# A change to a kernel

A Trainium2 kernel in raw Bass. Each change is traced through the code before it is run; then its result is given, and at the end why.

## The inputs

From the reference program:

~~~python
kernel_name = 'mk_macaron_d2_jaxref_r8_ffe9b1'
~~~

The reference program's inputs, by name, type and shape:

~~~text
L0_attn_x: float32 [4, 1024, 128]
L0_attn_W_in: float32 [128, 1056]
L0_attn_A_log: float32 [32]
L0_attn_dt_bias: float32 [32]
L0_attn_B_norm_bias: float32 [1, 64]
L0_attn_C_norm_bias: float32 [1, 64]
L0_attn_W_out: float32 [256, 128]
L0_ffn_Wg: float32 [128, 8]
L0_ffn_bg: float32 [8]
L0_ffn_W1: float32 [8, 128, 512]
L0_ffn_b1: float32 [8, 512]
L0_ffn_W2: float32 [8, 512, 128]
L0_ffn_b2: float32 [8, 128]
L1_attn_Wq: float32 [128, 128]
L1_attn_bq: float32 [128]
L1_attn_Wk: float32 [128, 128]
L1_attn_bk: float32 [128]
L1_attn_Wv: float32 [128, 128]
L1_attn_bv: float32 [128]
L1_attn_Wo: float32 [128, 128]
L1_attn_bo: float32 [128]
L1_ffn_base_w: float32 [128, 128]
L1_ffn_base_b: float32 [128]
L1_ffn_gate_w: float32 [10, 128]
L1_ffn_lora_A: float32 [8, 16, 128]
L1_ffn_lora_B: float32 [8, 128, 16]
~~~

## The kernel

This version passes the check below. Parts that the changes do not touch are left out, as marked.

~~~python
from contextlib import ExitStack
import numpy as np
import concourse.bass as bass
from concourse import mybir
ALU = mybir.AluOpType
ACT = mybir.ActivationFunctionType
F32 = mybir.dt.float32
F16 = mybir.dt.float16
I32 = mybir.dt.int32
AX_X = mybir.AxisListType.X
P = 128
D = 128
# ... lines 13 to 30 left out
class Core:
# ... lines 32 to 77 left out
    def count(self, t, counted=None):
        tile = bass.ds(t, 1)
        self.nc.vector.bn_stats(flat(self.stats[:, tile, :]), flat(self.x[:, tile, :])).then_inc(counted or self.tiles_counted, 1)
# ... lines 81 to 110 left out
def flat(ap):
    return ap.rearrange("p a b -> p (a b)")
def select_top2(nc, chain, logits, both, left, eq, key, top, order, E, left_ready):
# ... lines 114 to 125 left out
    chain.link(v.scalar_tensor_tensor(flat(logits), flat(both), -1e30, flat(logits), ALU.mult, ALU.add))
# ... lines 127 to 184 left out
        self.core, nc = core, core.nc
# ... lines 186 to 222 left out
class Preparation:
    def __init__(self, core, ctx, w):
        self.core, self.w = core, w
# ... lines 226 to 240 left out
        self.ps = ctx.enter_context(nc.psum_tensor("prep_ps", [P, 512], F32))
# ... lines 242 to 265 left out
    def act_bias(self, act):
        act.wait_ge(self.b_turned, 1)
        self.nc.scalar.copy(self.w.b1T[:], self.ps[:, 0:self.w.E * self.w.HC]).then_inc(self.b_ready, 1)
# ... lines 269 to 311 left out
    def act_halves(self, act, ps):
# ... lines 313 to 316 left out
        for i in range(2 * self.w.E + 2):
# ... lines 318 to 320 left out
            if i >= 2:
                act.wait_ge(self.low_made, i - 1)
                s.copy(self.chunk(i - 2)[3], ps[:, i % 2, :]).then_inc(self.low_ready, 1)
# ... lines 324 to 333 left out
def moe_ffn(core, tag, w, combine, after=None):
# ... lines 335 to 346 left out
    with ExitStack() as ctx:
# ... lines 348 to 354 left out
        with ExitStack() as rctx:
# ... lines 356 to 358 left out
            yT = rsb("yT", [P, 2, GROUP * P])
# ... lines 360 to 407 left out
            with nc.Block(no_gpsimd_drain=True) as block:
# ... lines 409 to 444 left out
                def _(dve):
# ... lines 446 to 483 left out
                    link(v.scalar_tensor_tensor(flat(logits[:]), flat(mine[:, 0]), -1e30, flat(logits[:]), ALU.mult, ALU.add))
# ... lines 485 to 490 left out
                    link(v.tensor_tensor_scan(flat(runs[:]), flat(go_on[:]), flat(both[:]), 0.0, ALU.mult, ALU.add))
                    v.tensor_copy(last16[:], runs[:, :, TILES - 1:TILES].rearrange("p e t -> p (e t)")).then_inc(last_ready, 1)
                    link(v.tensor_tensor(flat(both[:]), flat(runs[:]), flat(both[:]), ALU.subtract))
# ... lines 494 to 538 left out
                def _(pe):
# ... lines 540 to 546 left out
                    def score(g):
# ... lines 548 to 550 left out
                        for j in range(GROUP):
                            ins = t.matmul(ps_l[:, g % 2, j * E:(j + 1) * E], yT[:, g % 2, j * P:(j + 1) * P], w.wg[:],
# ... lines 553 to 588 left out
                def _(act):
# ... lines 590 to 597 left out
                    for g in range(GROUPS):
                        act.wait_ge(y_ready, g + 1)
                        s.copy(y16[:, g * GROUP:(g + 1) * GROUP, 0, :], y[:, g % YR]).then_inc(high_ready, 1)
# ... lines 601 to 603 left out
                        s.copy(yT[:, g % 2, :], ps_y[:, g % 2, :]).then_inc(yT_ready, 1)
# ... lines 605 to 624 left out
        with ExitStack() as ectx:
# ... lines 626 to 644 left out
            with nc.Block(no_gpsimd_drain=True) as block:
# ... lines 646 to 656 left out
                def _(pe):
# ... lines 658 to 668 left out
                    def first_layer(i):
                        pe.wait_ge(ygT_ready, i + 1)
                        e = bass.ds(owners[i], 1)
                        for c in range(HC):
# ... lines 673 to 677 left out
                            t.matmul(o, flat(high), ygT[:, i % 2, 0], start=True, stop=False)
                            t.matmul(o, flat(high), ygT[:, i % 2, 1], start=False, stop=False)
                            ins = t.matmul(o, flat(low), ygT[:, i % 2, 0], start=False, stop=True)
# ... lines 681 to 710 left out
                def _(act):
                    s.copy(ident16[:], core.ident[:]).then_inc(ident_ready, 1)
                    s.activation(core.warm[:], core.minus_half[:, 0:1], ACT.Gelu).then_inc(core.passed, 1)
                    owners = load_owners(act)
                    def copy_turned(i):
# ... lines 716 to 718 left out
                        s.copy(ygT[:, i % 2].rearrange("p n k -> p (n k)"), ps_t[:, i % 2, 0:2 * BLK]).then_inc(ygT_ready, 1)
# ... lines 720 to 787 left out
class Uses:
    GAP = 0.1
    def __init__(self, banks, full, free, streams):
# ... lines 791 to 793 left out
        read, at, moved = [0.0] * len(banks), {name: 0 for name in streams}, {name: 0.0 for name in streams}
        while at:
# ... lines 796 to 800 left out
            if when[name] < read[b]:
                moved[name] += read[b] - when[name] + 1e-5 * (1 + list(streams).index(name))
# ... lines 803 to 806 left out
            read[b] = start + done + moved[name] + self.GAP
# ... lines 808 to 824 left out
    def wait(self, eng, key):
        n, b = divmod(self.place[key], len(self.banks))
        eng.wait_ge(self.full[b], n + 1)
        return self.banks[b]
    def read(self, ins, key):
        ins.then_inc(self.free[self.place[key] % len(self.banks)], 1)
    def wait_read(self, eng, key):
        n, b = divmod(self.place[key], len(self.banks))
        eng.wait_ge(self.free[b], n + 1)
# ... lines 834 to 892 left out
def ssm(core, tag, weights, combine):
    core.next_stage()
    nc = core.nc
    NT, H, N, R, PD = BATCH_TILES, 32, 64, 2, 8
# ... lines 897 to 903 left out
    v, s_, t_, g_ = nc.vector, nc.scalar, nc.tensor, nc.gpsimd
    with ExitStack() as ctx:
# ... lines 906 to 910 left out
        yT = sb("yT", [P, NT * P])
# ... lines 912 to 943 left out
        S = {n: sem(n) for n in names}
# ... lines 945 to 970 left out
        uses = Uses([ring[:, i, :] for i in range(4)], [sem(f"full{i}") for i in range(4)], [sem(f"free{i}") for i in range(4)], streams)
# ... lines 972 to 995 left out
        with nc.Block(no_gpsimd_drain=True) as block:
            @block.tensor
            def _(pe):
                def project(g):
# ... lines 1000 to 1005 left out
                    for j in range(GROUP):
# ... lines 1007 to 1010 left out
                        uses.written(t_.matmul(ps[:, 0:RAW], yT[:, tile_columns(g % 2 * GROUP + j)], win[:, DI + XR:DP],
                                               start=True, stop=True), ("g", g, j))
                def widen(g):
                    for k, step in widths(g):
                        yield step
                        ps = uses.take(pe, ("x", g, k))
                        for i, j in enumerate([k] if k < 4 else [2 * (k - 4), 2 * (k - 4) + 1]):
                            w = win[:, 0:512] if k < 4 else win[:, 512:768]
                            ins = t_.matmul(ps if k < 4 else ps[:, i * 256:(i + 1) * 256], yT[:, tile_columns(g % 2 * GROUP + j)], w,
                                            start=True, stop=True)
                        uses.written(ins, ("x", g, k))
                def coefficients(b):
# ... lines 1023 to 1037 left out
                    t_.matmul(ps[:, 0:256], sums[:, 5, :], flat(sm["thm"][:]), start=True, stop=False, skip_group_check=True)
                    uses.written(t_.matmul(ps[:, H:256], sums[:, 7, :], flat(sm["thx"][:, 0:NT - 1]), start=False, stop=True,
# ... lines 1040 to 1043 left out
                    vn = flat(sm["vn"][:])
# ... lines 1045 to 1095 left out
                def levels(n):
# ... lines 1097 to 1123 left out
                    t_.matmul(ps_o[2][:, DI:], flat(bct[:, n % 2, 1:2, :]), state[:, n % 2, :], start=True, stop=True,
# ... lines 1125 to 1145 left out
            def _(act):
                def project(g):
# ... lines 1148 to 1153 left out
                    for j in range(GROUP):
                        n = slice(g * GROUP + j, g * GROUP + j + 1)
                        ins = s_.activation(y[:, j, :], core.x[:, g * GROUP + j, :], ACT.Identity, bias=core.tmp1[:, n], scale=core.rstd[:, n])
# ... lines 1157 to 1161 left out
                    uses.read(s_.copy(yT[:, h * GROUP * P:(h + 1) * GROUP * P], ps), ("g", g, "y"))
                    for j in range(GROUP):
# ... lines 1164 to 1167 left out
                        uses.read(s_.copy(raw[:, h * GROUP + j, :], ps[:, 0:RAW]), ("g", g, j))
# ... lines 1169 to 1173 left out
                    s_.activation(scratch[:].rearrange("p (t c) -> p t c", t=GROUP), raw[:, tiles, 0:3 * N], ACT.Square).then_inc(S["squared"], 1)
                def widen(g):
                    base = slots(g).start
                    for k, step in widths(g):
# ... lines 1178 to 1181 left out
                        if k < 4:
                            ins = s_.activation(zx[:, base + k, 0:512], ps, ACT.Silu)
                        else:
                            two = slice(base + 2 * (k - 4), base + 2 * (k - 4) + 2)
                            ins = s_.activation(zx[:, two, 512:768], ps.rearrange("p (t c) -> p t c", t=2), ACT.Silu)
                        uses.read(ins, ("x", g, k))
                def coefficients(b):
                    yield 1.6
                    act.wait_ge(S["dt_in_ready"], b + 1)
                    s_.activation(sm["e"][:], sm["u"][:], ACT.Exp).then_inc(S["dt_exp"], 1)
                    if b == 0:
                        act.wait_ge(weights.loaded, weights.LOADS)
                        s_.activation(A_b[:], A_b[:], ACT.Exp).then_inc(S["A_ready"], 1)
                    act.wait_ge(S["lam_in_ready"], b + 1)
                    s_.activation(sm["el"][:], sm["lam"][:], ACT.Exp, scale=-1.0).then_inc(S["lam_exp"], 1)
                    yield 2.4
                    act.wait_ge(S["dt_exp"], b + 1)
                    s_.activation(sm["u"][:], sm["e"][:], ACT.Ln, bias=1.0).then_inc(S["ln_done"], 1)
                    act.wait_ge(S["lam_exp"], b + 1)
                    s_.activation(sm["el"][:], sm["el"][:], ACT.Ln, bias=1.0).then_inc(S["el_done"], 1)
                    yield 5.3
                    act.wait_ge(S["ss_ready"], b + 1)
                    s_.activation(rs[:], ss[:], ACT.Ln).then_inc(S["rs_ready"], 1)
                    yield 7
                    act.wait_ge(S["el_done"], b + 1)
                    s_.activation(sm["lam"][:], sm["el"][:], ACT.Exp, scale=-1.0).then_inc(S["lam_done"], 1)
                    act.wait_ge(S["rs_ready"], 2 * b + 1)
                    s_.activation(rs[:], rs[:], ACT.Exp, scale=-0.5).then_inc(S["rs_ready"], 1)
                    act.wait_ge(S["rs_ready"], 2 * b + 2)
                    def scale_keys(h):
                        for t in range(h * GROUP, (h + 1) * GROUP):
                            for j in range(3):
                                bc = raw[:, t, j * N:(j + 1) * N]
                                ins = s_.mul(bc, bc, rs[:, t * 3 + j:t * 3 + j + 1])
                        ins.then_inc(S["bc_scaled"], 1)
                    def decays(n):
# ... lines 1218 to 1221 left out
                        if k0 == 0:
                            s_.activation(flat(sm["leafx"][:, n * GROUP:(n + 1) * GROUP]), ps[:, 0:P], ACT.Exp,
                                          scale=-1.0).then_inc(S["leafx_ready"], 1)
                        uses.read(s_.activation(outp[:, slots(g), k0:k0 + 4].rearrange("p t k h -> p k t h"),
# ... lines 1226 to 1233 left out
                    s_.activation(sm["sin"][:], sm["ang"][:], ACT.Sin).then_inc(S["sin_ready"], 1)
                    s_.activation(sm["cos"][:], sm["ang"][:], ACT.Sin, scale=0.5).then_inc(S["sin_ready"], 1)
                    act.wait_ge(S["sin_ready"], 4 * b + 2)
                    s_.activation(sm["cos"][:], sm["cos"][:], ACT.Square).then_inc(S["sin_ready"], 1)
                    act.wait_ge(S["sin_ready"], 4 * b + 3)
                    s_.activation(sm["cos"][:], sm["cos"][:], ACT.Copy, bias=1.0, scale=-2.0).then_inc(S["sin_ready"], 1)
                    yield 23
                    scale_keys(1)
                def copy_turned(n):
# ... lines 1243 to 1246 left out
                    uses.read(s_.copy(bct[:, n % 2].rearrange("p j t -> p (j t)"), ps[:, 0:2 * P]), ("t", n))
                def far_levels(n):
# ... lines 1249 to 1252 left out
                    s_.copy(far[0:96, n % 2], ps_s[0:96, n % 2, :, BLOCK:]).then_inc(S["far_ready"], 1)
                def square(n):
# ... lines 1255 to 1260 left out
                    s_.activation(usq[:], u[:, n % 2, :], ACT.Square, accum_out=uss[:, n % 2:n % 2 + 1]).then_inc(S["uss_ready"], 1)
                def turn_out(n):
# ... lines 1263 to 1266 left out
                    uses.read(s_.copy(uT[:, n % 2].rearrange("p i t -> p (i t)"), ps[:, 0:2 * P]), ("u", n))
# ... lines 1268 to 1328 left out
            def _(dve):
# ... lines 1330 to 1349 left out
                def coefficients(b):
# ... lines 1351 to 1381 left out
                    chain.link(v.tensor_scalar(flat(c["turn"]), ps[:, 0:256], 1.0 / TWO_PI, ROUND_MAGIC, ALU.mult, ALU.add))
                    chain.link(v.tensor_scalar(c["turn"], c["turn"], ROUND_MAGIC, None, ALU.subtract))
                    uses.read(v.scalar_tensor_tensor(flat(c["ang"]), flat(c["turn"]), -TWO_PI_HI, ps[:, 0:256], ALU.mult, ALU.add), ("c", b, "ang"))
# ... lines 1385 to 1389 left out
                    chain.link(v.tensor_tensor(flat(c["w"]), flat(c["g"]), ps[:, 0:256], ALU.add))
                    dve.wait_ge(S["leafx_ready"], 2 * b + 2)
                    for h in range(2):
# ... lines 1393 to 1401 left out
                        if h:
                            uses.read(ins, ("c", b, "vn"))
# ... lines 1404 to 1468 left out
                def states(n):
# ... lines 1470 to 1485 left out
                    if i:
                        uses.read(v.tensor_tensor(then, then, ps[:, 0:DI], ALU.add), ("st", n))
                    else:
                        if n:
                            dve.wait_ge(S["o_done"], 3 * n)
                        uses.read(v.tensor_copy(then, ps[:, 0:DI]), ("st", n))
# ... lines 1492 to 1511 left out
                def finish(n):
# ... lines 1513 to 1516 left out
                    uses.read(v.scalar_tensor_tensor(xt, ps[:, 0:D], urs[:, n % 2:n % 2 + 1], xt, ALU.mult, ALU.add), ("r", n))
# ... lines 1518 to 1609 left out
def layer1(core, tag, a, out, weights, combine):
# ... lines 1611 to 1619 left out
    PSLOTS = 14
    v, s_, t_, g_ = nc.vector, nc.scalar, nc.tensor, nc.gpsimd
    cut = Scores()
    NW = len(cut.works)
    with ExitStack() as ctx:
        def sb(name, shape, dt=F32):
            return ctx.enter_context(nc.sbuf_tensor(f"{tag}_{name}", shape, dt))
        def sem(name):
            return core.stage_sem(f"{tag}_{name}")
        ident16 = sb("ident16", [P, P], F16)
        wcat, lB, wqkv, wo, base_b, bias, order, tri = (weights.wcat, weights.lB, weights.wqkv, weights.wo, weights.base_b,
                                                        weights.bias, weights.order, weights.tri)
        T4 = GROUP * D
        y = [sb(f"y{i}", [P, GROUP, D]) for i in range(3)]
        yT = [sb(f"yT{i}", [P, T4]) for i in range(3)]
        z, zw, zwT = ([sb(f"{n}{i}", [P, GROUP, D]) for i in range(2)] for n in ("z", "zw", "zwT"))
        logits, left, eq, key, both = ([sb(f"{n}{i}", [P, GROUP, E]) for i in range(2)] for n in ("logits", "left", "eq", "key", "both"))
        te = [sb(f"te{i}", [P, GROUP, ET]) for i in range(2)]
        top, some = ([sb(f"{n}{i}", [P, GROUP]) for i in range(2)] for n in ("top", "some"))
        qk = sb("qk", [P, 2, GROUP, 2 * D])
        sq = sb("sq", [P, GROUP, 2 * D])
        ss, rn, rt = (sb(n, [P, GROUP * 2 * NH]) for n in ("ss", "rn", "rt"))
        split = sb("split", [P, GROUP, 2, NH, SPLIT, DK], F16)
        qkT = sb("qkT", [P, 2, HG, 2, TIME], F16)
        V = sb("V", [P, 2, BATCH_TILES, HG, HG, VW])
        vs = sb("vs", [P, 2, BATCH_TILES, HG, VP])
        probs = sb("probs", [P, PSLOTS, 2, 512])
        oTs = sb("oTs", [P, H])
        rec = sb("rec", [P, GROUP * HG])
        O = sb("O", [P, 2, GROUP, D])
        oT = sb("oT", [P, T4])
        bank = ctx.enter_context(nc.psum_tensor(f"{tag}_ps", [P, 5, 512], F32))
        bank2 = ctx.enter_context(nc.psum_tensor(f"{tag}_ps2", [P, 3, 512], F32))
        ps_s = [bank[:, 0:2, :], bank[:, 2:4, :]]
        ps_o = bank[:, 4, :]
        names = ("dve_chain pool_chain act_chain const_ready zeroed counted0 counted1 counted2 rstd0 rstd1 rstd2 y0 y1 y2 left0 left1 "
                 "exp0 exp1 zw0 zw1 base0 base1 z0 z1 x1 x2 x3 qk_taken v_taken squared ss_ready norm_ready qn_ready hi_ready split_ready "
                 "s_done e_done m_done pv_done v_staged oT_read o_done projected stored logits0 logits1 rec_ready").split()
        S = {n: sem(n) for n in names}
        def group(g):
            return slice(g * GROUP, (g + 1) * GROUP)
        BEGIN = 70
        M = [BEGIN + cut.first_work(g) for g in range(GROUPS)] + [BEGIN + NW]
        L1_AT = [0, 15] + [M[g] - (76 if g % 2 else 94) for g in range(2, GROUPS)]
        P_AT = [L1_AT[g] + 29 for g in range(GROUPS)]
        LAST_GATHER = [BEGIN + cut.last_work[s, len(cut.of(s)) - 1] + 2.6 for s in range(cut.steps)]
        E_AT = [LAST_GATHER[4 * g + 3] + 6 for g in range(GROUPS)]
        L2_AT = [E_AT[g] + 9 for g in range(GROUPS)]
        W_AT = -12
        streams = {"w": (W_AT, [(("w", 0), 0, 2), (("w", 1), 0.5, 2.5)])}
        streams |= {("o", s): (LAST_GATHER[s], [(("o", s), 3, 5)]) for s in range(cut.steps)}
        for g in range(GROUPS):
            for i, at in enumerate((L1_AT, L2_AT)):
                streams[i, g] = at[g], [((i, g, "y"), 6, 8), ((i, g, "base"), 10, 12), ((i, g, "z"), 10.8, 12.8),
                                        ((i, g, "gate"), 11.6, 13.4), ((i, g, "zw"), 21, 23), ((i, g, "moe"), 25, 27)]
            streams["p", g] = P_AT[g], [(("p", g, "y"), 6, 8), (("p", g, "qk0"), 10, 12), (("p", g, "qk1"), 10.8, 12.8), (("p", g, "v"), 11.6, 13.6)] + \
                [(("p", g, j), 32 + 1.2 * j, 34 + 1.2 * j) for j in range(GROUP)]
            streams["e", g] = E_AT[g], [(("e", g, "o"), 1, 3), (("e", g, "out"), 5, 7)]
        uses = Uses([bank2[:, i, :] for i in range(3)], [sem(f"full{i}") for i in range(3)], [sem(f"free{i}") for i in range(3)], streams)
        with nc.Block(no_gpsimd_drain=True) as block:
            @block.tensor
            def _(pe):
                def turn(key, src):
                    ps = uses.take(pe, key)
                    for j in range(GROUP):
                        ins = t_.transpose(ps[:, j * P:(j + 1) * P], src[:, j, :], core.ident[:])
                    uses.written(ins, key)
                def multiply(key, srcT, w, width):
                    ps = uses.take(pe, key)
                    for j in range(GROUP):
                        ins = t_.matmul(ps[:, j * width:(j + 1) * width], srcT[:, j * P:(j + 1) * P], w, start=True, stop=True)
                    uses.written(ins, key)
                def lora(i, g):
                    yield 6
                    pe.wait_ge(S[f"y{2 * i}"], g + 1)
                    turn((i, g, "y"), y[2 * i])
                    yield 10
                    uses.wait_read(pe, (i, g, "y"))
                    multiply((i, g, "base"), yT[2 * i], wcat[:, 0:D], D)
                    yield 10.8
                    multiply((i, g, "z"), yT[2 * i], wcat[:, D:2 * D], D)
                    yield 11.6
                    multiply((i, g, "gate"), yT[2 * i], wcat[:, 2 * D:2 * D + E], E)
                    yield 21
                    pe.wait_ge(S[f"zw{i}"], g + 1)
                    turn((i, g, "zw"), zw[i])
                    yield 25
                    uses.wait_read(pe, (i, g, "zw"))
                    multiply((i, g, "moe"), flat(zwT[i][:]), lB[:], D)
                def heads(g):
                    yield 6
                    pe.wait_ge(S["y1"], g + 1)
                    turn(("p", g, "y"), y[1])
                    yield 10
                    uses.wait_read(pe, ("p", g, "y"))
                    for n in range(2):
                        ps = uses.take(pe, ("p", g, ("qk0", "qk1")[n]))
                        for j in range(2):
                            ins = t_.matmul(ps[:, j * 2 * D:(j + 1) * 2 * D], yT[1][:, (2 * n + j) * P:(2 * n + j + 1) * P], wqkv[:, 0:2 * D],
                                            start=True, stop=True)
                        uses.written(ins, ("p", g, ("qk0", "qk1")[n]))
                        yield (10.8, 11.6)[n]
                    multiply(("p", g, "v"), yT[1], wqkv[:, 2 * D:3 * D], D)
                    yield 32
                    pe.wait_ge(S["split_ready"], g + 1)
                    for j in range(GROUP):
                        yield 32 + 1.2 * j
                        ps = uses.take(pe, ("p", g, j)).bitcast(F16)
                        for n in range(2 * HG):
                            ins = t_.transpose(ps[:, n * P:(n + 1) * P],
                                               split[:, j, n // HG, n % HG * HG:n % HG * HG + HG].rearrange("p h x d -> p (h x d)"), ident16[:])
                        uses.written(ins, ("p", g, j))
                def scores():
                    for w, (s, visits) in enumerate(cut.works):
                        yield BEGIN + w - 1.1
                        g, hg, b = s // 4, s % 4, s // 8
                        if s % 4 == 0 and w == cut.first_work(g):
                            uses.wait_read(pe, ("p", g, GROUP - 1))
                            uses.wait_read(pe, ("p", g, GROUP - 2))
                        if w >= 2:
                            pe.wait_ge(S["e_done"], cut.exps_done[w - 2])
                        for part in range(2):
                            for i, (f, h) in enumerate(visits):
                                r = slice(h * 32, h * 32 + 32)
                                for kb, q0, width, at in cut.of(s)[f][part:part + 1]:
                                    ins = t_.matmul(ps_s[w % 2][:, i, at:at + width], qkT[r, b % 2, hg, 1, kb * P:(kb + 1) * P],
                                                    qkT[r, b % 2, hg, 0, q0:q0 + width], start=True, stop=True, skip_group_check=True)
                        ins.then_inc(S["s_done"], 1)
                def gathers():
                    for s in range(cut.steps):
                        NF = len(cut.of(s))
                        for f in range(NF):
                            w = cut.last_work[s, f]
                            yield max(BEGIN + w + 2.6, LAST_GATHER[s - 1] + 2.2 if s and f == 0 else 0)
                            pe.wait_ge(S["e_done"], cut.exps_done[w])
                            pe.wait_ge(S["m_done"], cut.masks_done[w])
                            if f == 0:
                                pe.wait_ge(S["v_staged"], s + 1)
                                if s:
                                    pe.wait_ge(S["oT_read"], s)
                            for kb, q0, width, at in cut.of(s)[f]:
                                for h in range(HG):
                                    n, i = cut.where[s, f, h]
                                    ins = t_.matmul(ps_o[VP * h:VP * h + VP, q0 % H:q0 % H + width], vs[:, s % 2, kb, h, :],
                                                    probs[:, n % PSLOTS, i, at:at + width],
                                                    start=(f == 0), stop=(f == NF - 1), skip_group_check=True)
                            ins.then_inc(S["pv_done"], 1)
                def turn_sums():
                    for s in range(cut.steps):
                        yield uses.at(("o", s), 3)
                        pe.wait_ge(S["oT_read"], s + 1)
                        ps = uses.take(pe, ("o", s))
                        for j in range(GROUP):
                            ins = t_.transpose(ps[:, j * P:(j + 1) * P], oTs[:, j * P:(j + 1) * P], core.ident[:])
                        uses.written(ins, ("o", s))
                def project(g):
                    yield 1
                    pe.wait_ge(S["o_done"], 4 * g + 4)
                    turn(("e", g, "o"), O[:, g % 2])
                    yield 5
                    uses.wait_read(pe, ("e", g, "o"))
                    multiply(("e", g, "out"), oT, wo[:], D)
                def turn_weights():
                    pe.wait_ge(weights.loaded, weights.LOADS)
                    for half in range(2):
                        yield 0.5 * half
                        ps = uses.take(pe, ("w", half))
                        for n, (src, k, _) in enumerate(weights.turns[4 * half:4 * half + 4]):
                            ins = t_.transpose(ps[:, n * P:n * P + k], src, core.ident[0:k, 0:k])
                        uses.written(ins, ("w", half))
                    yield 12
                    uses.wait_read(pe, ("w", 0))
                    uses.wait_read(pe, ("w", 1))
                pe.wait_ge(S["const_ready"], 1)
                interleave([(0, uses.moving("w", turn_weights())), (0, scores()), (0, gathers()), (0, turn_sums())] +
                           [(0, uses.moving(("e", g), project(g))) for g in range(GROUPS)] +
                           [(0, uses.moving(("p", g), heads(g))) for g in range(GROUPS)] +
                           [(0, uses.moving((i, g), lora(i, g))) for i in range(2) for g in range(GROUPS)])
# ... lines 1798 to 1813 stand in the diff
                        act.wait_ge(S[f"left{i}"], 2 * g)
                    uses.read(s_.copy(flat(logits[i][:]), ps[:, 0:GROUP * E]), (i, g, "gate"))
                    yield 16.8
# ... lines 1817 to 1827 stand in the diff
                        act.wait_ge(S["ss_ready"], g)
                    s_.activation(sq[:], qk[:, g % 2], ACT.Square).then_inc(S["squared"], 1)
                    yield 19
                    act.wait_ge(S["ss_ready"], g + 1)
                    if g:
                        act.wait_ge(S["qn_ready"], g)
                    s_.activation(rn[:], ss[:], ACT.Ln).then_inc(S["act_chain"], 1)
                    act.wait_ge(S["act_chain"], g + 1)
                    s_.activation(rn[:], rn[:], ACT.Exp, scale=-0.5).then_inc(S["norm_ready"], 1)
                    for j in range(GROUP):
                        yield 33.8 + 1.2 * j, ("p", g, j)
                        b, at = g // 2, (g % 2 * GROUP + j) * P
                        ps = uses.wait(act, ("p", g, j)).bitcast(F16)
                        uses.read(s_.copy(qkT[:, b % 2, :, :, at:at + P].rearrange("p g n c -> p n g c"),
                                          ps.rearrange("p (n g c) -> p n g c", n=2, g=HG)), ("p", g, j))
                def exps():
                    for w, (s, visits) in enumerate(cut.works):
                        yield BEGIN + w
                        act.wait_ge(S["s_done"], w + 1)
                        if w >= PSLOTS:
                            before, read = cut.works[w - PSLOTS]
                            act.wait_ge(S["pv_done"], cut.flushes[before, read[-1][0]])
                        for i, n, width in cut.runs[w]:
                            s_.activation(probs[:, w % PSLOTS, i:i + n, 0:width], ps_s[w % 2][:, i:i + n, 0:width], ACT.Exp,
                                          scale=SCALE / (UNIT * UNIT)).then_inc(S["e_done"], 1)
                def project(g):
                    yield 3, ("e", g, "o")
                    ps = uses.wait(act, ("e", g, "o"))
                    if g:
                        uses.wait(act, ("e", g - 1, "out"))
                    uses.read(s_.copy(oT[:], ps), ("e", g, "o"))
                def turn_weights():
                    for half in range(2):
                        yield 1.8 + 0.5 * half, ("w", half)
                        ps = uses.wait(act, ("w", half))
                        for n, (_, k, dst) in enumerate(weights.turns[4 * half:4 * half + 4]):
                            ins = s_.copy(dst, ps[:, n * P:n * P + k])
                        uses.read(ins, ("w", half))
                s_.preload_act_table_set("natural_log_exp_and_others")
                interleave([(0, uses.moving("w", turn_weights())), (0, exps())] +
                           [(0, uses.moving(("e", g), project(g))) for g in range(GROUPS)] +
                           [(0, uses.moving(("p", g), heads(g))) for g in range(GROUPS)] +
                           [(0, uses.moving((i, g), lora(i, g))) for i in range(2) for g in range(GROUPS)])
            @block.gpsimd
            def _(pool):
                chain = Chain(pool, S["pool_chain"])
                def norm(i, g):
                    yield 0
                    if i:
                        pool.wait_ge(S[f"counted{i}"], g + 1)
                    else:
                        pool.wait_ge(combine.counted, (g + 1) * GROUP)
                    ts = group(g)
                    even, odd = core.stats[:, ts, 1], core.stats[:, ts, 4]
                    half, var, mean = core.tmp1[:, ts], core.tmp2[:, ts], core.mean[:, ts]
                    g_.tensor_tensor(half, even, odd, ALU.subtract).then_inc(chain.sem, 1)
                    g_.tensor_tensor(mean, even, odd, ALU.add).then_inc(chain.sem, 1)
                    chain.n += 2
                    chain.link(g_.tensor_tensor(var, core.stats[:, ts, 2], core.stats[:, ts, 5], ALU.add))
                    chain.link(g_.tensor_tensor(half, half, half, ALU.mult))
                    g_.tensor_scalar(mean, mean, 0.5, None, ALU.mult).then_inc(chain.sem, 1)
                    g_.tensor_scalar(half, half, 0.25, None, ALU.mult).then_inc(chain.sem, 1)
                    chain.n += 2
                    pool.wait_ge(chain.sem, chain.n)
                    yield 1.5
                    chain.link(g_.tensor_scalar(var, var, 1.0 / D, LN_EPS, ALU.mult, ALU.add))
                    chain.link(g_.tensor_tensor(var, var, half, ALU.add))
                    g_.tensor_tensor(core.rstd[:, ts], var, core.minus_half[:, 0:GROUP], ALU.pow).then_inc(S[f"rstd{i}"], 1)
                def heads(g):
                    yield 23
                    pool.wait_ge(S["qn_ready"], g + 1)
                    if g:
                        uses.wait(pool, ("p", g - 1, GROUP - 1))
                        uses.wait(pool, ("p", g - 1, GROUP - 2))
                    for n in range(2):
                        qn = qk[:, g % 2].rearrange("p j (n h d) -> p j n h d", n=2, d=DK)[:, :, n]
                        for m in range(2):
                            g_.tensor_copy(split[:, :, n, :, m if n == 0 else 2 * m, :], qn).then_inc(S["hi_ready"], 1)
                            yield 23.7 + 1.4 * n + 0.7 * m
                def values():
                    for s in range(cut.steps):
                        g, hg, b = s // 4, s % 4, s // 8
                        yield M[0] - 3 if s == 0 else (LAST_GATHER[s - 2] + 2.4 if s >= 2 else M[0] - 2.5) if s % 4 else max(
                            LAST_GATHER[s - 2] + 2.4, uses.at(("p", g), 15.6))
                        if hg == 0:
                            pool.wait_ge(S["v_taken"], g + 1)
                        if s >= 2:
                            pool.wait_ge(S["pv_done"], cut.flushes[s - 2, len(cut.of(s - 2)) - 1])
                        nt = GROUP * (g % 2 + 1)
                        g_.tensor_copy(vs[:, s % 2, 0:nt, :, 0:VW], V[:, b % 2, 0:nt, hg]).then_inc(S["v_staged"], 1)
                def masks():
                    for w, (s, visits) in enumerate(cut.works):
                        yield BEGIN + w + 1.2
                        if cut.masks[w]:
                            pool.wait_ge(S["e_done"], cut.exps_done[w])
                        for i, n, at, _ in cut.masks[w]:
                            p = probs[:, w % PSLOTS, i:i + n, at:at + P]
                            g_.affine_select(p, p, [[0, n], [1, P]], ALU.is_ge, 0.0, base=0, channel_multiplier=-1).then_inc(S["m_done"], 1)
                g_.memset(vs[:], 0.0).then_inc(S["zeroed"], 1)
                pool.wait_ge(S["zeroed"], 1)
                def fetch(g):
                    for j in range(GROUP):
                        yield 4 * j if g >= 2 else j
                        tile = g * GROUP + j
                        if tile >= GRING:
                            pool.wait_ge(combine.x_added, 2 * (tile - GRING) + 2)
                        combine.fetch_row(tile, 0)
                        yield 4 * j + 2 if g >= 2 else j
                        combine.fetch_row(tile, 1)
                interleave([(0, masks()), (0, values())] + [(L1_AT[g] - (9 if g < 2 else 23), fetch(g)) for g in range(GROUPS)] + [(0, uses.moving(("p", g), heads(g))) for g in range(GROUPS)] +
                           [(at[g], norm(i, g)) for i, at in enumerate((L1_AT, P_AT, L2_AT)) for g in range(GROUPS)])
                core.clear(pool)
            @block.vector
            def _(dve):
                chain = Chain(dve, S["dve_chain"])
                shape = [P, GROUP, E]
                def normalize(i, g):
                    dve.wait_ge(S[f"rstd{i}"], g + 1)
                    for j in range(GROUP):
                        ins = core.normalize(y[i][:, j, :], g * GROUP + j)
                    ins.then_inc(S[f"y{i}"], 1)
                def count(i, g):
                    for j in range(GROUP):
                        tile = slice(g * GROUP + j, g * GROUP + j + 1)
                        ins = v.bn_stats(flat(core.stats[:, tile, :]), flat(core.x[:, tile, :]))
                    ins.then_inc(S[f"counted{i}"], 1)
                def lora(i, g):
                    lg, lf, e, k, bo, tp = logits[i][:], left[i][:], eq[i][:], key[i][:], both[i][:], top[i][:]
                    xg = core.x[:, group(g), :]
                    top_b = tp.unsqueeze(2).broadcast_to(shape)
                    def pick():
                        chain.link(v.tensor_reduce(tp, lg, AX_X, ALU.max))
                        chain.link(v.tensor_tensor(e, lg, top_b, ALU.is_equal))
                        chain.link(v.tensor_tensor(k, e, order[:].unsqueeze(1).broadcast_to(shape), ALU.mult))
                    yield 4
# ... lines 1963 to 1973 stand in the diff
                    v.tensor_tensor(lf, lg, top_b, ALU.subtract).then_inc(S[f"left{i}"], 1)
                    dve.wait_ge(S[f"left{i}"], 2 * g + 1)
                    chain.link(v.tensor_reduce(tp, k, AX_X, ALU.max))
                    chain.link(v.tensor_tensor(bo, k, top_b, ALU.is_equal))
                    yield 16
                    chain.link(v.scalar_tensor_tensor(flat(lg), flat(bo), -1e30, flat(lg), ALU.mult, ALU.add))
                    pick()
                    chain.link(v.tensor_reduce(tp, k, AX_X, ALU.max))
                    v.tensor_tensor(k, k, top_b, ALU.is_equal).then_inc(S[f"left{i}"], 1)
                    dve.wait_ge(S[f"left{i}"], 2 * g + 2)
                    yield 18.4
                    chain.link(v.tensor_tensor(bo, bo, k, ALU.add))
                    dve.wait_ge(S[f"exp{i}"], g + 1)
                    chain.link(v.tensor_tensor(te[i][:], lf[:, :, 0:ET], bo[:, :, 0:ET], ALU.mult))
                    chain.link(v.tensor_reduce(tp, te[i][:], AX_X, ALU.add))
                    chain.link(v.scalar_tensor_tensor(some[i][:], tp, 0.0, tp, ALU.is_equal, ALU.add))
                    chain.link(v.reciprocal(tp, some[i][:]))
                    chain.link(v.tensor_tensor(te[i][:], te[i][:], tp.unsqueeze(2).broadcast_to([P, GROUP, ET]), ALU.mult))
                    yield 19.2
                    uses.wait_read(dve, (i, g, "z"))
                    if g:
                        uses.wait(dve, (i, g - 1, "zw"))
                    v.tensor_tensor(zw[i][:].rearrange("p j (e r) -> p (j e) r", e=ET), z[i][:].rearrange("p j (e r) -> p (j e) r", e=ET),
                                    te[i][:].rearrange("p j e -> p (j e)").unsqueeze(2).broadcast_to([P, GROUP * ET, RANK]),
                                    ALU.mult).then_inc(S[f"zw{i}"], 1)
                    yield 22.8, (i, g, "zw")
                    ps = uses.wait(dve, (i, g, "zw"))
                    if g:
                        uses.wait(dve, (i, g - 1, "moe"))
                    uses.read(v.tensor_copy(flat(zwT[i][:]), ps), (i, g, "zw"))
                    yield 26.8, (i, g, "moe")
                    ps = uses.wait(dve, (i, g, "moe"))
                    dve.wait_ge(S[f"base{i}"], g + 1)
                    uses.read(v.tensor_tensor(xg, xg, ps.rearrange("p (j d) -> p j d", j=GROUP), ALU.add), (i, g, "moe"))
                    if i == 0:
                        uses.wait_read(dve, (i, g, "moe"))
                        count(1, g)
                def take_experts(g):
                    for j in range(GROUP):
                        yield 0.7 * j
                        combine.add(dve, g * GROUP + j)
                def heads(g):
                    b, half = g // 2, g % 2
                    yield 4
# ... lines 2018 to 2023 stand in the diff
                        if g >= 2 and n == 0:
                            dve.wait_ge(S["split_ready"], g - 1)
                        ins = v.tensor_tensor(qk[:, g % 2, 2 * n:2 * n + 2, :], ps.rearrange("p (j d) -> p j d", j=2),
                                              bias[:, 0:2 * D].unsqueeze(1).broadcast_to([P, 2, 2 * D]), ALU.add)
                        uses.read(ins, ("p", g, ("qk0", "qk1")[n]))
                    yield 13.4, ("p", g, "v")
                    uses.wait_read(dve, ("p", g, "qk0"))
                    uses.wait_read(dve, ("p", g, "qk1"))
                    dve.sem_inc(S["qk_taken"], 2)
                    ps = uses.wait(dve, ("p", g, "v"))
                    if b >= 2:
                        dve.wait_ge(S["v_staged"], 8 * (b - 1))
                    ins = v.tensor_tensor(V[:, b % 2, half * GROUP:(half + 1) * GROUP].rearrange("p t g h d -> p t (g h) d")[:, :, :, 0:DK],
                                          ps.rearrange("p (t h d) -> p t h d", t=GROUP, d=DK),
                                          bias[:, 2 * D:3 * D].rearrange("p (h d) -> p h d", d=DK).unsqueeze(1)
                                          .broadcast_to([P, GROUP, NH, DK]), ALU.add)
                    uses.read(ins, ("p", g, "v"))
                    yield 16.5
                    uses.wait_read(dve, ("p", g, "v"))
                    dve.sem_inc(S["v_taken"], 1)
                    dve.wait_ge(S["squared"], g + 1)
                    chain.link(v.tensor_reduce(ss[:], sq[:].rearrange("p j (h d) -> p (j h) d", d=DK), AX_X, ALU.add))
                    v.tensor_scalar(ss[:], ss[:], 1e-16, None, ALU.max).then_inc(S["ss_ready"], 1)
                    yield 21
                    dve.wait_ge(S["norm_ready"], g + 1)
                    chain.link(v.tensor_tensor(rt[:], rn[:], rn[:], ALU.mult))
                    chain.link(v.tensor_tensor(rt[:], rt[:], ss[:], ALU.mult))
                    chain.link(v.tensor_scalar(rt[:], rt[:], -0.5, 1.5, ALU.mult, ALU.add))
                    chain.link(v.tensor_tensor(rt[:], rt[:], rn[:], ALU.mult))
                    yield 21.6
                    qkh = qk[:, g % 2].rearrange("p j (h d) -> p (j h) d", d=DK)
                    v.scalar_tensor_tensor(qkh, qkh, UNIT, rt[:].unsqueeze(2).broadcast_to([P, GROUP * 2 * NH, DK]),
                                           ALU.mult, ALU.mult).then_inc(S["qn_ready"], 1)
                    for n in range(2):
                        qn = qk[:, g % 2].rearrange("p j (n h d) -> p j n h d", n=2, d=DK)[:, :, n]
                        for m in range(2):
                            yield 27.5 + 1.6 * n + 0.8 * m
                            hi, lo = ((m, 2 + m) if n == 0 else (2 * m, 2 * m + 1))
                            dve.wait_ge(S["hi_ready"], 4 * g + 2 * n + m + 1)
                            ins = v.tensor_tensor(split[:, :, n, :, lo, :], qn, split[:, :, n, :, hi, :], ALU.subtract)
                    ins.then_inc(S["split_ready"], 1)
                def close():
                    for s in range(cut.steps):
                        g, hg = s // 4, s % 4
                        yield LAST_GATHER[s] + 1.4
                        dve.wait_ge(S["pv_done"], cut.flushes[s, len(cut.of(s)) - 1])
                        if s:
                            uses.wait(dve, ("o", s - 1))
                        v.tensor_copy(oTs[:], ps_o).then_inc(S["oT_read"], 1)
                        yield uses.at(("o", s), 4.8)
                        o = uses.wait(dve, ("o", s)).rearrange("p (t h d) -> p t h d", t=GROUP, h=HG)
                        v.reciprocal(rec[:].rearrange("p (t h) -> p t h", h=HG).unsqueeze(3), o[:, :, :, DK:VW]).then_inc(S["rec_ready"], 1)
                        dve.wait_ge(S["rec_ready"], s + 1)
                        if hg == 0 and g >= 2:
                            uses.wait(dve, ("e", g - 2, "o"))
                        ins = v.tensor_tensor(O[:, g % 2, :, hg * 32:(hg + 1) * 32].rearrange("p t (h d) -> p t h d", d=DK), o[:, :, :, 0:DK],
                                              rec[:].rearrange("p (t h) -> p t h", h=HG).unsqueeze(3)
                                              .broadcast_to([P, GROUP, HG, DK]), ALU.mult)
                        uses.read(ins, ("o", s))
                        yield uses.at(("o", s), 5.2)
                        uses.wait_read(dve, ("o", s))
                        dve.sem_inc(S["o_done"], 1)
                def project(g):
                    xg = core.x[:, group(g), :]
                    yield 6.8, ("e", g, "out")
                    ps = uses.wait(dve, ("e", g, "out"))
                    uses.read(v.scalar_tensor_tensor(xg, ps.rearrange("p (j d) -> p j d", j=GROUP), 0.5, xg, ALU.mult, ALU.add), ("e", g, "out"))
# ... lines 2091 to 2113 left out
        core = Core(nc, ctx, a["L0_attn_x"], consts)
# ... lines 2115 to 2154 left out
~~~

## The check

Each version is built for the chip and then run in the instruction-level simulator with its race detector on. The run must end, and the outputs must be finite and agree with the reference within bounds. A version can fail by a data race, a semaphore race, a deadlock, NaN or inf, wrong values, a read of memory that it has not written, or a refusal by the build. The simulator fills memory that was never written with NaN and refuses most reads of bytes that still belong to an earlier tile.

## Change 1, to the kernel above

~~~diff
--- before.py
+++ after.py
@@ -1798,16 +1798,6 @@
             @block.scalar
             def _(act):
                 def lora(i, g):
-                    yield 8, (i, g, "y")
-                    ps = uses.wait(act, (i, g, "y"))
-                    if g:
-                        uses.wait(act, (i, g - 1, "gate"))
-                    uses.read(s_.copy(yT[2 * i][:], ps), (i, g, "y"))
-                    yield 12.6, (i, g, "z")
-                    ps = uses.wait(act, (i, g, "z"))
-                    if g:
-                        act.wait_ge(S[f"zw{i}"], g)
-                    uses.read(s_.copy(flat(z[i][:]), ps), (i, g, "z"))
                     yield 13.2, (i, g, "gate")
                     ps = uses.wait(act, (i, g, "gate"))
                     if g:
@@ -1817,11 +1807,6 @@
                     act.wait_ge(S[f"left{i}"], 2 * g + 1)
                     s_.activation(flat(left[i][:]), flat(left[i][:]), ACT.Exp).then_inc(S[f"exp{i}"], 1)
                 def heads(g):
-                    yield 8, ("p", g, "y")
-                    ps = uses.wait(act, ("p", g, "y"))
-                    if g:
-                        uses.wait(act, ("p", g - 1, "v"))
-                    uses.read(s_.copy(yT[1][:], ps), ("p", g, "y"))
                     yield 14
                     act.wait_ge(S["qk_taken"], 2 * g + 2)
                     if g:
@@ -1963,11 +1948,21 @@
                     if g:
                         uses.wait(dve, (i, g - 1, "y"))
                     normalize(2 * i, g)
+                    yield 8, (i, g, "y")
+                    ps = uses.wait(dve, (i, g, "y"))
+                    if g:
+                        uses.wait(dve, (i, g - 1, "gate"))
+                    uses.read(v.tensor_copy(yT[2 * i][:], ps), (i, g, "y"))
                     yield 12, (i, g, "base")
                     ps = uses.wait(dve, (i, g, "base"))
                     uses.read(v.scalar_tensor_tensor(xg, ps.rearrange("p (j d) -> p j d", j=GROUP), 0.5, xg, ALU.mult, ALU.add), (i, g, "base"))
                     uses.wait_read(dve, (i, g, "base"))
                     v.tensor_tensor(xg, xg, base_b[:].unsqueeze(1).broadcast_to([P, GROUP, D]), ALU.add).then_inc(S[f"base{i}"], 1)
+                    yield 12.8, (i, g, "z")
+                    ps = uses.wait(dve, (i, g, "z"))
+                    if g:
+                        dve.wait_ge(S[f"zw{i}"], g)
+                    uses.read(v.tensor_copy(flat(z[i][:]), ps), (i, g, "z"))
                     yield 15.2
                     uses.wait_read(dve, (i, g, "gate"))
                     pick()
@@ -2018,6 +2013,11 @@
                     if g:
                         uses.wait(dve, ("p", g - 1, "y"))
                     normalize(1, g)
+                    yield 8, ("p", g, "y")
+                    ps = uses.wait(dve, ("p", g, "y"))
+                    if g:
+                        uses.wait(dve, ("p", g - 1, "v"))
+                    uses.read(v.tensor_copy(yT[1][:], ps), ("p", g, "y"))
                     for n in range(2):
                         yield 11.8 + 0.8 * n, ("p", g, ("qk0", "qk1")[n])
                         ps = uses.wait(dve, ("p", g, ("qk0", "qk1")[n]))
~~~

### Trace

1. The hunks in order.
   - Hunk 1, ACT `lora`: drops the PSUM copies into `yT[2 * i]` (key "y") and `z[i]` (key "z"), with waits on "gate" of g-1 and on `S[f"zw{i}"] >= g`.
   - Hunk 2, ACT `heads`: drops the copy into `yT[1]`, with its wait on "v" of g-1.
   - Hunk 3, DVE `lora`: adds the "y" copy at 8 and the "z" copy at 12.8, with the same waits issued by DVE.
   - Hunk 4, DVE `heads`: adds the `yT[1]` copy at 8.
   - The affected PSUM is the three banks of `bank2`, with their `full`/`free` semaphores.

2. Are the operands legal? A `bank2[:, i, :]` entry is [128, 512] fp32. `yT` is [P, T4], where T4 = 4*128 = 512, and `flat(z[i][:])` is 512 wide. VectorE may read one PSUM tensor and write SBUF, as the Trainium skill's PSUM page states. No narrow PSUM write appears, so legality closes.

3. Does "y" keep its orders? PE does `turn((i, g, "y"), y[2 * i])`, DVE waits on `full`, copies, and increments `free` on the copy. PE then does `uses.wait_read(pe, (i, g, "y"))` before "base"; "z" and "gate" follow on the same queue. Overwriting `yT` for g waits on "gate" of g-1, the last reader. RAW and WAR close by semaphores, for `yT[1]` as well through "qk0" and "v".

4. Can a different increment meet a `free` wait? `take` belongs to the left-out lines, but `written`, `wait` and `read` use the same keys and places as before. Each moved key still has exactly one `free` increment, on a copy. Only the engine changes, so no extra increment exists.

5. Does the RAW on `z[i]` survive with both ends on DVE? The product into `zw` still begins with `uses.wait_read(dve, (i, g, "z"))`, a completion wait. The WAR is `dve.wait_ge(S[f"zw{i}"], g)`. No data race there.

6. That last wait has changed character. It used to be ACT waiting for a DVE increment; now DVE waits for its own, made by the `zw` product of g-1 under `yield 19.2`. It can be met only if DVE issues `zw(g-1)` before `z(g)`. Since DVE interleaves streams by time, the question is whether L1_AT[g] + 12.8 always exceeds L1_AT[g-1] + 19.2, that is, whether stream starts differ by at least 6.4.

7. First trip: L1_AT starts `[0, 15]`. z(1) falls at 27.8 and zw(0) at 19.2, so the wait for 1 is met. From g = 2 the start is `M[g] - (76 if g % 2 else 94)` read literally: 76 for odd g and 94 for even g. Then L1_AT[3] - L1_AT[2] = (M[3] - M[2]) + 18, and L1_AT[4] - L1_AT[3] = (M[4] - M[3]) - 18.

8. The sizes of M come from work counts. `Scores` is left out, but the printed uses bound it. An even group sees 4 key tiles (`nt = GROUP * (g % 2 + 1)`) with causal masks: widths 512, 384, 256 and 128 pack into 3 fields of 512, at most two parts per field. Four heads give 12 visits, two per work, so 6 works a step and 24 per group. An odd group adds four full fields: 7 fields, 14 works a step, 56 per group. `PSLOTS = 14` agrees with that count.

9. If works run step by step, M = 70, 94, 150, 174, 230. L1_AT[2] = 150 - 94 = 56, L1_AT[3] = 174 - 76 = 98, L1_AT[4] = 230 - 94 = 136, and L1_AT[5] = 254 - 76 = 178, if there are that many groups. The gaps are 41 (15 to 56), 42, 38 and 42, all far above 6.4. zw(2) at 75.2 precedes z(3) at 110.8; zw(3) at 117.2 precedes z(4) at 148.8. The self-wait closes, and shifts from `Uses` are small against these margins.

10. Does i = 1 keep that order? L2_AT follows E_AT, which follows `LAST_GATHER[4 * g + 3]`; successive values lie one group of works apart, about 56 or 24. Both exceed 6.4, so `zw1` is met as well.

11. Can the new DVE waits form a cycle with PE? "y" is written at 6 and read at 8; "z" is written at 10.8 and read at 12.8. These are the times declared in `streams`. PE's "base" at 10 needs the "y" copy at 8, and DVE's "base" add at 12 comes later. For `heads`, "y" at 8 precedes "qk0" at 11.8, and PE waits for it at 10. Each added wait points to an earlier time. The old ACT "z" time was 12.6; 12.8 equals the declared read.

12. Is a wait inside DVE order itself reversed? The "y" copy needs "gate" of g-1, issued by PE at 11.6 of the previous stream; with gaps of 15 or more this is earlier. The `yT[1]` copy needs "v" of g-1, at 11.6 of a `P_AT` stream with the same gaps. At 19.2 DVE waits for its "z" copy at 12.8 in the same generator, so program order places it first.

13. What did the removed ACT blocks order for others? ACT "gate" still waits on its own key and `left`; ACT `heads` at 14 still waits on `qk_taken`, which DVE raises after "qk0" and "qk1" are read. `turn_weights` is untouched, and PE still waits for both of its reads. Nothing relied on ACT having made the moved copies except the keyed `free` waits. The remaining ACT work cannot block these DVE copies, since their inputs come from PE.

14. Does the DVE neighbourhood hold a hazard? After the "y" copy comes the "base" update of `core.x`, disjoint from `yT`. After the `base_b` add comes the "z" copy, writing `z`. The in-place `xg` pair keeps its `wait_read`. The Trainium skill's VectorE page warns that the DRAIN does not make same-engine RAW safe; every same-engine RAW here has a semaphore wait. PSUM banks stay keyed, so no two engines meet in one bank.

15. Weighing: values are the same fp32 copies, all orders are kept by semaphores, and the riskiest new access is the `z` overwrite behind DVE's own `zw` increment. `dve.wait_ge(S[f"zw{i}"], g)` closes it as a race, and the stream gaps of steps 7 to 10 close it as a deadlock. The remaining uncertainty is the left-out interleaving and `Scores`. The forecast is a pass.

Verdict before the run: it passes the check (chance of passing: 66 in 100).

### Result

The version failed with a data race.

~~~text
RaceCondition: Single-core race (core 0)
READ(last_wcat) without proper synchronization with prior op WRITE(last_wcat) which is Activation instruction #956, but this READ is only synchronized with Activation instructions through #955.
Prior Instruction I-27116 : ACT TensorCopy wait:S[l1_full1]>=1 out=[dt.float32@last_wcat_set:[[266, 128], [1, 128]]] in=[dt.float32@l1_ps2_set+512:[[1536, 128], [1, 128]]] 
Current Instruction I-23588 :  PE Matmult wait:S[l1_free0]>=1 out=[dt.float32@l1_ps2_set:[[1536, 128], [1, 128]]] in=[dt.float32@last_wcat_set:[[266, 128], [1, 128]], dt.float32@l1_yT0_set:[[512, 128], [1, 128]]] start_tensor_calc=True stop_tensor_calc=True tile_size=(128, 128) tile_position=(0, 0) 
~~~

## Trying a fix

PE's "base" matmul (#I-23588) reads `wcat[:, 0:D]`; ACT's first copy out of bank 1, ("w", 1), wrote it as Activation #956. PE's free0 wait covers only ("w", 0), through #955. `Uses` starts `read` at 0.0, so the "w" stream at -12 is likely moved by about 12. PE's waits after `yield 12` then fall near 12, behind "base" at 10, "z" at 10.8 and "gate" at 11.6. Earlier, the ACT "y" copy followed all weight copies on ACT's queue, and PE's wait for it covered them. Moving that copy to DVE removed the cover. PE needs the ("w", 1) wait before "base", between the turns and 10. Moving this one yield covers every wcat reader.

~~~diff
--- before.py
+++ after.py
@@ -1788,5 +1788,5 @@
                             ins = t_.transpose(ps[:, n * P:n * P + k], src, core.ident[0:k, 0:k])
                         uses.written(ins, ("w", half))
-                    yield 12
+                    yield 4
                     uses.wait_read(pe, ("w", 0))
                     uses.wait_read(pe, ("w", 1))
~~~

Both weight waits should now fall near 4 in PE's order, before the first lora turn at 6 and all three wcat multiplies. ACT's weight copies at 1.8 and 2.3 need only PE's earlier weight turns, so the earlier wait makes no cycle. The count stays 1 on each bank. What remains is the left-out interleaving and a second order that the moved ACT copies may have supplied; the printed keyed waits show none. Chance of passing: 86 in 100.

The patched version passed the check.

The run bears out that PE's wait for ("w", 1) came too late; it does not show by how much. The shift of about 12 and the place where `yield 4` lands rest on the left-out interleaving. The patch cures the fault and keeps the whole change. It gives up one overlap: PE likely holds the "y" turn until the weight copies land. The waits could stand directly before "base" in `lora` instead, so that their place ahead of it would not depend on times; the weight turns would still have to come earlier on PE. The patched version was not run on a chip.

## Why change 1 failed

A read must be synchronized with the completion of the write it depends on; the rule comes from the message. Before the change, `uses.wait_read(pe, (i, g, "y"))` gave that order indirectly, through a later copy on the writer's engine. A chip would be exposed too: nothing before the matmul holds PE for the weight copy, and the Trainium skill's architecture page says that engines synchronize only through semaphores.

The trace in hindsight. Step 13 went wrong: "Nothing relied on ACT having made the moved copies except the keyed `free` waits." It noted that "PE still waits for both of its reads", without asking where those waits are issued relative to "base". Their nominal place, -12 + 12 = 0 against 10, looks safe, but `Uses` delays streams (`moved[name] += ...`), and nothing in `lora` itself names `wcat`'s writer. Listing every operand of "base" would have exposed the dependence on ACT's order. The last sentence of step 13 does not hold either: PE, which writes the inputs of the moved copies, itself waits for ACT, through the `free` counts that ACT's reads raise and through `S["e_done"]`.

Step 3 likewise closed "base" on `yT` alone. Step 15's "all orders are kept by semaphores" repeats the error. Step 9 called shifts from `Uses` small against the margins of its own wait without computing them, and no step applied them to the "w" stream. Step 11's cycle argument also used only nominal times; the patched version ran to its end, so no deadlock showed there.

To carry over. When a copy moves to another engine, list all operands of the instruction that waits on that copy, and of those queued behind it: the wait may also have covered earlier writes by the old engine, such as weights set up in a separately scheduled stream.
